# A change to a kernel

A Trainium2 kernel in raw Bass. Each change is traced through the code before it is run; then its result is given, and at the end why.

## The inputs

From the reference program:

~~~python
kernel_name = 'mk_xattn_seq_d4_seqx_r4_9c9aa0'
~~~

The reference program's inputs, by name, type and shape:

~~~text
x: float32 [8, 100, 512]
ctx_2048: float32 [8, 361, 512]
mask_BxS2_ik0: int32 [8, 361]
mask_Bx1xSxS2_ff0: float32 [8, 1, 100, 361]
L0_xattn_q_w: float32 [512, 512]
L0_xattn_q_b: float32 [512]
L0_xattn_kv_w: float32 [512, 1024]
L0_xattn_kv_b: float32 [1024]
L0_xattn_out_w: float32 [512, 512]
L0_xattn_out_b: float32 [512]
L0_xattn_postnorm_w: float32 [512]
L0_xattn_mlp_w1: float32 [512, 2048]
L0_xattn_mlp_b1: float32 [2048]
L0_xattn_mlp_w2: float32 [2048, 512]
L0_xattn_mlp_b2: float32 [512]
L1_xattn_ln1_w: float32 [512]
L1_xattn_ln1_b: float32 [512]
L1_xattn_ln2_w: float32 [512]
L1_xattn_ln2_b: float32 [512]
L1_xattn_maa_x: float32 [512]
L1_xattn_maa_w: float32 [512]
L1_xattn_maa_k: float32 [512]
L1_xattn_maa_v: float32 [512]
L1_xattn_maa_r: float32 [512]
L1_xattn_maa_g: float32 [512]
L1_xattn_maa_w1: float32 [512, 160]
L1_xattn_maa_w2: float32 [5, 32, 512]
L1_xattn_time_decay: float32 [512]
L1_xattn_decay_w1: float32 [512, 64]
L1_xattn_decay_w2: float32 [64, 512]
L1_xattn_faaaa: float32 [32, 16, 1]
L1_xattn_Wr: float32 [512, 512]
L1_xattn_Wk: float32 [512, 512]
L1_xattn_Wv: float32 [512, 512]
L1_xattn_Wg: float32 [512, 512]
L1_xattn_Wo: float32 [512, 512]
L1_xattn_gn_w: float32 [512]
L1_xattn_gn_b: float32 [512]
L1_xattn_fmaa_k: float32 [512]
L1_xattn_fmaa_r: float32 [512]
L1_xattn_fWk: float32 [512, 512]
L1_xattn_fWr: float32 [512, 512]
L1_xattn_fWv: float32 [512, 512]
L2_xattn_ln1_scale: float32 [512]
L2_xattn_ln1_offset: float32 [512]
L2_xattn_wq1: float32 [512, 2048]
L2_xattn_bq1: float32 [2048]
L2_xattn_wk1: float32 [512, 2048]
L2_xattn_bk1: float32 [2048]
L2_xattn_wv1: float32 [512, 2048]
L2_xattn_bv1: float32 [2048]
L2_xattn_wo1: float32 [2048, 512]
L2_xattn_bo1: float32 [512]
L2_xattn_bias_k1: float32 [1, 1, 16, 128]
L2_xattn_bias_v1: float32 [1, 1, 16, 128]
L2_xattn_ln2_scale: float32 [512]
L2_xattn_ln2_offset: float32 [512]
L2_xattn_wq2: float32 [512, 2048]
L2_xattn_bq2: float32 [2048]
L2_xattn_wk2: float32 [512, 2048]
L2_xattn_bk2: float32 [2048]
L2_xattn_wv2: float32 [512, 2048]
L2_xattn_bv2: float32 [2048]
L2_xattn_wo2: float32 [2048, 512]
L2_xattn_bo2: float32 [512]
L2_xattn_bias_k2: float32 [1, 1, 16, 128]
L2_xattn_bias_v2: float32 [1, 1, 16, 128]
L2_xattn_ln_mlp_scale: float32 [512]
L2_xattn_ln_mlp_offset: float32 [512]
L2_xattn_w_fc1: float32 [512, 2048]
L2_xattn_b_fc1: float32 [2048]
L2_xattn_w_fc2: float32 [2048, 512]
L2_xattn_b_fc2: float32 [512]
L3_xattn_Wq: float32 [512, 512]
L3_xattn_bq: float32 [512]
L3_xattn_Wk: float32 [512, 128]
L3_xattn_bk: float32 [128]
L3_xattn_Wv: float32 [512, 128]
L3_xattn_bv: float32 [128]
L3_xattn_Wo: float32 [512, 512]
L3_xattn_bo: float32 [512]
L3_xattn_gamma: float32 [512]
L3_xattn_beta: float32 [512]
~~~

## The kernel

This version passes the check below. Parts that the changes do not touch are left out, as marked.

~~~python
from contextlib import ExitStack
import concourse.bass as bass
from concourse import mybir
F32 = mybir.dt.float32
F32R = mybir.dt.float32r
I32 = mybir.dt.int32
ALU = mybir.AluOpType
ACT = mybir.ActivationFunctionType
AX = mybir.AxisListType
P = 128
B, L, D = 8, 100, 512
S = 361
KT = D // P
HALF = 4 * L
HALVES = B * L // HALF
MASKED = -1e30
# ... lines 17 to 22 left out
class Split:
    def __init__(self, ctx, nc, name, shape, side="left"):
        self.hi = ctx.enter_context(nc.sbuf_tensor(f"{name}_hi", shape, F32R, side=side))
        self.lo = ctx.enter_context(nc.sbuf_tensor(f"{name}_lo", shape, F32R, side=side))
    def round(self, act, cut, value):
        return act.activation(cut(self.hi), value, ACT.Copy)
    def rest(self, dve, cut, value):
        return dve.tensor_tensor(cut(self.lo), value, cut(self.hi).bitcast(F32), ALU.subtract)
# ... lines 31 to 33 left out
        self.hi, self.lo = parts.hi, parts.lo
def product(pe, out, a, b, cut_a, cut_b, start, stop):
    pe.matmul(out, cut_a(a.hi), cut_b(b.hi), start=start, stop=False)
    pe.matmul(out, cut_a(a.hi), cut_b(b.lo), start=False, stop=False)
    return pe.matmul(out, cut_a(a.lo), cut_b(b.hi), start=False, stop=stop)
def at(batch, events, event, back=0):
    return events * (batch + 2 - back) + event + 1
# ... lines 41 to 77 left out
def setup(nc, k, ins, ctx, pre):
    k.ident = ctx.enter_context(nc.sbuf_tensor("ident", [P, P], F32))
# ... lines 80 to 83 left out
    k.X = ctx.enter_context(nc.sbuf_tensor("X", [L, B, D], F32))
# ... lines 85 to 96 left out
    with ExitStack() as own:
# ... lines 98 to 100 left out
        ps_kv = own.enter_context(nc.psum_tensor("ps_kv_b", [P, KT], F32))
        ps = own.enter_context(nc.psum_tensor("ps_setup", [P, len(PARAM_TILES), P], F32))
# ... lines 103 to 114 left out
        def _(dve):
# ... lines 116 to 120 left out
            dve.tensor_copy(k.params[:, tile, first:first + n], ps_kv[:]).then_inc(copied, 1)
# ... lines 122 to 169 left out
        def _(pe):
# ... lines 171 to 175 left out
            for t in range(len(PARAM_TILES)):
                last = pe.transpose(ps[:, t, :], rows[:, t, :], k.ident[:])
            last.then_inc(turned, 1)
def load_tokens_of(sp, k, ins, b):
    whole = 3 * T0
    rest = S - whole
# ... lines 182 to 184 left out
    sp.dma_start(hcat[0:rest, 3, :], context[b, whole:S, :]).then_inc(k.tokens_loaded[b % 2], 16)
    sp.dma_start(hcat[rest:rest + L, 3, :], ins["x"][b]).then_inc(k.tokens_loaded[b % 2], 16)
def layer0_attention(nc, k, ins, ctx, attT):
# ... lines 188 to 216 left out
    BANKS = 2
    number = {tile: n for n, tile in enumerate(started)}
    def sem(name):
        return k.sems.take(name)
    with ExitStack() as own:
# ... lines 222 to 294 left out
        def _(sp):
# ... lines 296 to 298 left out
            def load_mask(b):
                if b:
                    sp.wait_ge(masked, b)
                sp.dma_start(mask_i[:], mask[b:b + 1, :].squeeze(0).partition_broadcast(L)).then_inc(mask_loaded, 16)
# ... lines 303 to 308 left out
            for b in range(B):
# ... lines 310 to 312 left out
                for part, src in (("hi", hT[b % 2].hi), ("lo", hT[b % 2].lo)):
                    sp.dma_start(k.ctxT[part][b].bitcast(F32), src[:, :, 0:S + 1].bitcast(F32)).then_inc(ctxT_stored[b % 2], 16)
# ... lines 315 to 330 left out
        def _(pool):
            k.sems.clear_ended(pool)
            for h in range(HEADS):
# ... lines 334 to 342 left out
                if 0 <= b < B:
                    pool.tensor_tensor(k.Y[:, b, :], k.X[:, b, :], k.out_rows["out_b"][:], ALU.add).then_inc(residual, 1)
# ... lines 345 to 437 left out
        def _(act):
            def evacuate(kind, b, j):
                s, src = b % 2, bank(kind, b, j)
                if kind == "t":
# ... lines 442 to 446 left out
                    hT[s].round(act, lambda y: y[:, j, :], src[:, 0:N0]).then_inc(rounded, 1)
# ... lines 448 to 465 left out
            for t in range(KT):
                act.wait_ge(kv_loaded[t], 16)
                for n, w in enumerate((keys_w, values_w)):
                    w.round(act, lambda y: y[:, t, :], kv_w[t % 2][:, n:2 * D:2]).then_inc(w_rounded, 1)
# ... lines 470 to 474 left out
            for g in range(HEADS + ATTEND):
# ... lines 476 to 488 left out
                if h >= 0 and h % H0 == H0 - 1:
                    b = h // H0
                    act.wait_ge(attended, QUADS * (b + 1))
                    act.activation(attT[:, :, b * L:(b + 1) * L], ps_att[:, 0:QUADS * L].rearrange("p (m l) -> p m l", l=L),
                                   ACT.Copy).then_inc(att_copied, 1)
        @block.vector
        def _(dve):
            def evacuate(kind, b, j):
                s, src = b % 2, bank(kind, b, j)
                if kind == "t":
                    dve.wait_ge(rounded, KT * b + j + 1)
                    hT[s].rest(dve, lambda y: y[:, j, :], src[:, 0:N0]).then_inc(rest_done, 1)
# ... lines 501 to 513 left out
                elif kind == "o":
                    dve.wait_ge(out_done, b + 1)
                    dve.wait_ge(residual, b + 1)
                    dve.tensor_tensor(k.Y[:, b, :], k.Y[:, b, :], src[0:L, :], ALU.add).then_inc(out_added, 1)
# ... lines 518 to 536 left out
            for s in range(2):
                dve.memset(mask_add[s][:, S:S + L], 0.0)
                last = dve.memset(mask_add[s][:, S + L:N0], MASKED)
            last.then_inc(prepared, 1)
            for t in range(KT):
                for n, w in enumerate((keys_w, values_w)):
                    dve.wait_ge(w_rounded, 2 * t + n + 1)
                    w.rest(dve, lambda y: y[:, t, :], kv_w[t % 2][:, n:2 * D:2]).then_inc(w_split, 1)
# ... lines 545 to 572 left out
class Tiles:
# ... lines 574 to 589 left out
        before = self.first[stage] + j - len(self.banks)
# ... lines 591 to 595 left out
    def wait_out(self, eng, stage, tiles=None):
        last = {}
# ... lines 598 to 609 left out
    for half in range(halves):
# ... lines 611 to 629 left out
def round_tiles(act, tiles, stage, split, whole, rounded):
    for j in range(2 * KT):
        half, t = divmod(j, KT)
        tiles.wait_out(act, stage, [j])
        split.round(act, lambda x: half_tokens(x, t, half), half_tokens(whole, t, half)).then_inc(rounded, 1)
def split_tiles(dve, split, whole, rounded):
    for j in range(2 * KT):
        half, t = divmod(j, KT)
# ... lines 638 to 643 left out
def norm_half_dve(dve, k, src, dst, stats, eps, half, n):
    sem = k.stat_sem
    for c in range(4):
        b = 4 * half + c
        last = dve.bn_stats(stats.six[:, b, :], src[:, b, :])
    last.then_inc(sem["summed"], 1)
    dve.wait_ge(sem["summed"], n + 1)
    for c in range(4):
        b = 4 * half + c
        last = dve.bn_aggr(stats.mean_var[:, b, :], stats.six[:, b, :])
    last.then_inc(sem["aggregated"], 1)
    dve.wait_ge(sem["aggregated"], n + 1)
    r = slice(4 * half, 4 * half + 4)
    dve.tensor_scalar(stats.shifted[:, r], stats.mean_var[:, r, 1], eps, None, ALU.add).then_inc(sem["shifted"], 1)
    dve.wait_ge(sem["inverted"], n + 1)
    for c in range(4):
        b = 4 * half + c
        dve.tensor_scalar(dst[:, b, :], src[:, b, :], stats.mean_var[:, b, 0:1], stats.inverse[:, b:b + 1],
                          ALU.subtract, ALU.mult).then_inc(sem["normed"], 1)
# ... lines 663 to 676 left out
def norm_features(nc, k, ctx, name, dst, scale, offset, eps, split=None, state=None, add_row=None, halves=HALVES,
# ... lines 678 to 682 left out
    with ExitStack() as own:
# ... lines 684 to 686 left out
        tiles = Tiles(k, name, psum_banks(nc, own, f"{name}_ps", 8), [("T", halves * KT, "ad")])
# ... lines 688 to 712 left out
        def _(pe):
            turn_tokens(pe, k, tiles, "T", N, lambda b: pe.wait_ge(k.stat_sem["normed"], 4 * n0 + b + 1), halves)
        @block.scalar
        def _(act):
            for j in tiles.mine("a", "T"):
                half, t = divmod(j, KT)
                tiles.wait_filled(act, "T", j)
                act.activation(tile_of(t, half), by_batch(tiles.bank("T", j)[:, 0:HALF]), ACT.Identity,
                               bias=column(k, offset, t), scale=column(k, scale, t)).then_inc(tiles.emptied["a"], 1)
            if split is not None:
                round_tiles(act, tiles, "T", split, dst, rounded)
        @block.vector
        def _(dve):
            for half in range(halves):
                norm_half_dve(dve, k, k.X, N, stats, eps, half, n0 + half)
            for j in tiles.mine("d", "T"):
                half, t = divmod(j, KT)
                tiles.wait_filled(dve, "T", j)
                dve.tensor_scalar(tile_of(t, half), by_batch(tiles.bank("T", j)[:, 0:HALF]), column(k, scale, t),
                                  column(k, offset, t), ALU.mult, ALU.add).then_inc(tiles.emptied["d"], 1)
# ... lines 733 to 760 left out
def mlp(nc, k, ctx, name, hT, w1, w2, bias1, func, first):
# ... lines 762 to 768 left out
    with ExitStack() as own:
        own.callback(k.sems.end_phase)
        up_w = Split(own, nc, f"{name}_up", [P, KT, F_MLP])
        down_w = Split(own, nc, f"{name}_down", [P, FT, D])
        staged = first.staged
        g = [own.enter_context(nc.sbuf_tensor(f"{name}_g{i}", [P, HALF], F32)) for i in range(2)]
        gT = [Split(own, nc, f"{name}_gT{i}", [P, CHUNK, HALF]) for i in range(2)]
# ... lines 776 to 793 left out
        def piece_of(kind, c):
            if kind == "up":
                cols = slice(c * CHUNK * P, (c + 1) * CHUNK * P)
# ... lines 797 to 863 left out
        def _(act):
            def round_piece(kind, c):
# ... lines 866 to 868 left out
                weight.round(act, cut, view(staged[n % STAGES])).then_inc(w_rounded, 1)
            def copy_sums(act, steps):
# ... lines 871 to 873 left out
                for m in range(0, KT, 2):
                    act.activation(staged[m][:, 0:HALF], sums[m][:, 0:HALF], ACT.Copy).then_inc(copied_act, 1)
            round_piece("up", 0)
            for step in range(STEPS):
# ... lines 878 to 882 left out
                for f in range(CHUNK):
# ... lines 884 to 892 left out
                    gT[step % 2].round(act, lambda x: x[:, f, :], g[n % 2][:]).then_inc(g_rounded, 1)
# ... lines 894 to 897 left out
        def _(dve):
            def split_piece(kind, c):
# ... lines 900 to 902 left out
                weight.rest(dve, cut, view(staged[n % STAGES])).then_inc(w_split, 1)
# ... lines 904 to 909 left out
            def add(b):
                dve.wait_ge(token_turned, b + 1)
                x = k.X[:, b, :]
                dve.tensor_tensor(x, x, token_bank(b)[0:L, :], ALU.add).then_inc(added, 1)
            split_piece("up", 0)
            for step in range(STEPS):
# ... lines 916 to 920 left out
                for f in range(CHUNK):
                    n = step * CHUNK + f
                    dve.wait_ge(g_rounded, n + 1)
                    gT[step % 2].rest(dve, lambda x: x[:, f, :], g[n % 2][:]).then_inc(g_split, 1)
                    if half > 0:
                        for b in ADD_AT.get((c, f), ()):
                            add(b)
# ... lines 928 to 930 left out
            for b in range(4, B):
                add(b)
def layer0_output(nc, k, ins, ctx, attT, split, prefetch):
    with ExitStack() as own:
# ... lines 935 to 938 left out
        last = B - 1
# ... lines 940 to 954 left out
        def _(pe):
            for t in range(KT):
                mm = pe.matmul(tiles.bank("out", 0)[0:L, :], attT[:, t, last * L:(last + 1) * L], out_w[:, t, :],
# ... lines 958 to 961 left out
        def _(pool):
            k.sems.clear_ended(pool)
            for half in range(HALVES):
                r = slice(4 * half, 4 * half + 4)
# ... lines 966 to 968 left out
            for b in range(B):
                pool.tensor_tensor(k.X[:, b, :], k.X[:, b, :], mlp_b2[:], ALU.add)
        @block.scalar
        def _(act):
            tiles.wait_out(act, "out")
            act.activation(square[:], Y[:, last, :], ACT.Square, accum_out=sum_squares[:, last:B]).then_inc(squared, 1)
            for j in tiles.mine("a", "hT"):
                tiles.wait_filled(act, "hT", j)
                act.activation(half_tokens(hT, j % KT, j // KT), tiles.bank("hT", j)[:, 0:HALF], ACT.Copy,
# ... lines 978 to 980 left out
        def _(dve):
            for half in range(HALVES):
                r = slice(4 * half, 4 * half + 4)
                if half:
                    tiles.wait_filled(dve, "out", 0)
                    dve.tensor_tensor(Y[:, last, :], Y[:, last, :], tiles.bank("out", 0)[0:L, :], ALU.add
                                      ).then_inc(tiles.emptied["d"], 1)
                    dve.wait_ge(squared, 1)
                dve.tensor_scalar(mean_square[:, r], sum_squares[:, r], 1.0 / D, 1e-6, ALU.mult, ALU.add
                                  ).then_inc(meaned, 1)
                dve.wait_ge(inverted, half + 1)
                for c in range(4):
                    b = 4 * half + c
                    dve.tensor_scalar(Y[:, b, :], Y[:, b, :], inverse[:, b:b + 1], None, ALU.mult
                                      ).then_inc(normed, 1)
            for j in tiles.mine("d", "hT"):
                tiles.wait_filled(dve, "hT", j)
                dve.tensor_scalar(half_tokens(hT, j % KT, j // KT), tiles.bank("hT", j)[:, 0:HALF],
                                  column(k, "L0_xattn_postnorm_w", j % KT), None, ALU.mult
                                  ).then_inc(tiles.emptied["d"], 1)
            split_tiles(dve, split, hT, rounded)
H1, N1 = 32, 16
# ... lines 1003 to 1005 left out
PREV = L + 1
def prev_tokens(t, tile, half, first):
    return t[:, tile, 4 * half:4 * half + 4, first:first + L]
def by_batch(ap):
    return ap.rearrange("p (b l) -> p b l", l=L)
# ... lines 1011 to 1018 left out
def copy_weight(tiles, engine, eng, stage, dst):
    for t in tiles.mine(engine, stage):
        tiles.wait_filled(eng, stage, t)
        if engine == "a":
            eng.activation(dst[:, t, :], tiles.bank(stage, t)[:], ACT.Copy).then_inc(tiles.emptied["a"], 1)
# ... lines 1024 to 1027 left out
        for half in range(HALVES):
# ... lines 1029 to 1036 left out
def layer1_mixing(nc, k, ins, ctx, xa, T):
    with ExitStack() as own:
# ... lines 1039 to 1041 left out
        def sem(name):
            return k.sems.take(name)
# ... lines 1044 to 1091 left out
        def _(pe):
            pe.wait_ge(small, 16)
            for half in range(HALVES):
                for part in range(2):
                    j = 2 * half + part
                    tiles.wait_free(pe, "t", j)
                    for t in range(KT):
                        if j == 0:
                            pe.wait_ge(first_mixed, t + 1)
                        rows = slice(0, P) if part == 0 else slice(P, P + F_MIX)
# ... lines 1102 to 1142 left out
        def _(act):
            for half in range(HALVES):
                for part in range(2):
                    j = 2 * half + part
                    tiles.wait_filled(act, "t", j)
                    dst = t_four if part == 0 else t_last
                    n = P if part == 0 else F_MIX
                    act.activation(dst[:, half * HALF:(half + 1) * HALF], tiles.bank("t", j)[0:n, 0:HALF], ACT.Tanh
                                   ).then_inc(tiles.emptied["a"], 1)
            def finish(n):
                f = BRANCHES[n]
                if f == "w":
# ... lines 1155 to 1159 left out
                    for j in range(2 * KT):
                        m, half = divmod(j, HALVES)
                        tiles.wait_filled(act, "decay2", j)
                        w = prev_tokens(T["w"], m, half, 1)
                        act.activation(w, by_batch(tiles.bank("decay2", j)[:, 0:HALF]), ACT.Exp,
# ... lines 1165 to 1167 left out
                else:
                    for j in range(2 * KT):
                        m, half = divmod(j, HALVES)
                        tiles.wait_filled(act, f"out_{f}", j)
                        act.activation(half_tokens(T[f], m, half), tiles.bank(f"out_{f}", j)[:, 0:HALF],
                                       ACT.Silu if f == "g" else ACT.Copy).then_inc(tiles.emptied["a"], 1)
# ... lines 1174 to 1178 left out
        def _(dve):
            dve.memset(w2[:], 0.0).then_inc(zeroed, 1)
            dve.memset(T["w"][:, :, :, 0], 0.0)
            for t in range(KT):
                dve.tensor_tensor(by_batch(sx[:, t, :]), xa[:, t, :, 0:L], xa[:, t, :, 1:PREV], ALU.subtract
                                  ).then_inc(differed, 1)
            for t in range(KT):
                dve.wait_ge(differed, t + 1)
                dve.scalar_tensor_tensor(by_batch(mixed[0][:, t, :]), by_batch(sx[:, t, :]),
                                         column(k, "L1_xattn_maa_x", t), xa[:, t, :, 1:PREV], ALU.mult, ALU.add
                                         ).then_inc(first_mixed, 1)
            for n, f in enumerate(BRANCHES):
                if f != "w":
                    copy_weight(tiles, "d", dve, f"W{f}", turned[(n - 1) % 2])
                if n == 1:
                    tiles.wait_out(dve, "t")
                for j in range(2 * KT):
                    m, half = divmod(j, HALVES)
                    tiles.wait_filled(dve, f"mix_{f}", j)
                    if n >= 2 and j == 0:
                        back = BRANCHES[n - 2]
                        tiles.wait_filled(dve, "decay1" if back == "w" else f"out_{back}",
                                          (HALVES if back == "w" else 2 * KT) - 1)
                    dve.scalar_tensor_tensor(half_tokens(mixed[(n + 1) % 2], m, half),
                                             tiles.bank(f"mix_{f}", j)[:, 0:HALF], column(k, f"L1_xattn_maa_{f}", m),
                                             half_tokens(sx, m, half), ALU.add, ALU.mult
                                             ).then_inc(tiles.emptied["d"], 1)
        @block.gpsimd
        def _(pool):
            k.sems.clear_ended(pool)
            for n, f in enumerate(BRANCHES):
                for j in range(2 * KT):
                    m, half = divmod(j, HALVES)
                    tiles.wait_out(pool, f"mix_{f}", [j])
                    dst = by_batch(half_tokens(mixed[(n + 1) % 2], m, half))
                    pool.tensor_tensor(dst, dst, prev_tokens(xa, m, half, 1), ALU.add).then_inc(completed, 1)
# ... lines 1215 to 1220 stand in the diff
            return own.enter_context(nc.sbuf_tensor(name, shape, F32))
        def sem(name):
# ... lines 1223 to 1236 stand in the diff
        built = sem("l1s_built")
        spread_dve, spread_act = sem("l1s_spread_dve"), sem("l1s_spread_act")
        blank, gather_built = sem("l1s_gather_blank"), sem("l1s_gather_built")
        spreaded = sem("l1s_spread")
        started = sem("l1s_started")
        keyed = sem("l1s_keyed")
        scanned = sem("l1s_scanned")
        received = sem("l1s_received")
        gathered = sem("l1s_gathered")
        y_copied = sem("l1s_y_copied")
# ... lines 1247 to 1252 stand in the diff
            for b in range(B):
                src = context[b, 2:2 + N1, :].rearrange("r d -> (r d)").rearrange("(k p t) -> p k t", p=P, t=N1)
                with nc.allow_non_contiguous_dma("64-byte rows of the starting state"):
                    sp.dma_start(start[:, :, b, :], src).then_inc(loaded, 16)
            prefetch(sp)
        @block.gpsimd
# ... lines 1259 to 1264 stand in the diff
                last = pool.tensor_copy(gather[:, t, t:P:N1], k.same_head[:, t:P:N1])
            last.then_inc(gather_built, 1)
            pool.sem_inc(received, 2 * N1)
            with pool.Fori(0, KT) as m:
                for t in range(N1):
                    if t == 0:
                        pool.wait_ge(r_copied, at(m, 1, 0))
                    pool.wait_ge(scanned, at(m, N1, t))
                    pool.wait_ge(gathered, at(m, N1, t - GATHER))
                    pool.tensor_tensor(rs[t % GATHER][:], by_batch(r_tile[:]),
                                       state[t % 2][:, :, 0:L], ALU.mult).then_inc(received, 1)
        @block.vector
        def _(dve):
            dve.sem_inc(keyed, 2 * N1)
            dve.sem_inc(scanned, 2 * N1)
            ident = k.ident[:].rearrange("p (h t) -> p h t", t=N1)
            dve.tensor_reduce(rows[:], k.ident[:].rearrange("p (h t) -> p t h", t=N1), AX.X, ALU.add)
            dve.tensor_reduce(k.head_of[:], ident, AX.X, ALU.add).then_inc(built, 1)
            dve.wait_ge(built, 1)
            dve.tensor_copy(k.same_head[:].rearrange("p (h t) -> p h t", t=N1),
# ... lines 1285 to 1291 stand in the diff
            last.then_inc(spread_dve, 1)
            with dve.Fori(0, KT) as m:
# ... lines 1294 to 1305 stand in the diff
                        dve.wait_ge(started, at(m, N1, u))
                        dve.wait_ge(received, at(m, N1, u - 2))
# ... lines 1308 to 1321 stand in the diff
            last.then_inc(spread_act, 1)
            act.wait_ge(loaded, 16 * B)
            with act.Fori(0, KT) as m:
# ... lines 1325 to 1332 stand in the diff
                               ps_y[:, :, 0:HALF], ACT.Copy).then_inc(y_copied, 1)
        @block.tensor
        def _(pe):
# ... lines 1336 to 1352 stand in the diff
                        u = t - GATHER
                        pe.wait_ge(received, at(m, N1, u))
                        if u == 0:
                            pe.wait_ge(y_copied, at(m, 1, -1))
                        for half in range(HALVES):
                            mm = pe.matmul(ps_y[:, half, 0:HALF], gather[:, u, :],
                                           rs[u % GATHER][:].rearrange("p b l -> p (b l)")[:, half * HALF:(half + 1) * HALF],
                                           start=(u == 0), stop=(u == N1 - 1))
                        mm.then_inc(gathered, 1)
def layer1_output(nc, k, ins, ctx, T, yT, natural, loaded):
    HEADS_P = P // N1
    GROUP_P = P // KT
    with ExitStack() as own:
        own.callback(k.sems.end_phase)
        def sb(name, shape):
            return own.enter_context(nc.sbuf_tensor(name, shape, F32))
        def sem(name):
            return k.sems.take(name)
        turned = sb("Wo_turned", [P, KT, D])
        head_mean = sb("head_mean", [P, P])
        gather_head = sb("gather_head", [P, GROUP_P])
        heads_wide = sb("heads_wide", [P, KT, GROUP_P])
# ... lines 1375 to 1384 left out
        keyed = sem("l1o_keyed")
# ... lines 1386 to 1394 left out
        def group(m):
            return slice(GROUP_P * m, GROUP_P * (m + 1))
        @block.tensor
        def _(pe):
# ... lines 1399 to 1403 left out
            for stage, weights, src, ready in (
                    ("own", k.same_head, own_key, lambda j: pe.wait_ge(keyed, j % KT + 1)),
# ... lines 1406 to 1429 left out
        def _(act):
            copy_weight(tiles, "a", act, "Wo", turned)
            tiles.wait_filled(act, "turn", 0)
            act.activation(spread_head[:], tiles.bank("turn", 0)[:, 0:P], ACT.Copy).then_inc(tiles.emptied["a"], 1)
# ... lines 1434 to 1446 left out
        def _(pool):
# ... lines 1448 to 1450 left out
            for j in range(2 * KT):
                tiles.wait_out(pool, "own", [j])
                pool.tensor_tensor(tile_of(yT, j), tile_of(yT, j), tile_of(square, j), ALU.add).then_inc(added, 1)
            for j in range(2 * KT):
                pool.wait_ge(offset, j + 1)
                pool.tensor_tensor(tile_of(yT, j), tile_of(yT, j), tile_of(T["g"], j), ALU.mult).then_inc(gated, 1)
        @block.vector
        def _(dve):
            dve.tensor_scalar(head_mean[:], k.same_head[:], 1.0 / N1, None, ALU.mult)
            for t in range(KT):
                dve.scalar_tensor_tensor(own_key[:, t, :], T["r"][:, t, :], column(k, "L1_xattn_faaaa", t),
                                         T["k"][:, t, :], ALU.mult, ALU.mult).then_inc(keyed, 1)
            dve.wait_ge(blank, 1)
            dve.tensor_scalar(gather_head[:, 0:HEADS_P], k.head_of[:], 1.0 / N1, None, ALU.mult)
            dve.tensor_copy(heads_wide[:, :, 0:HEADS_P], k.head_of[:].unsqueeze(1).broadcast_to([P, KT, HEADS_P])
                            ).then_inc(built, 1)
            for j in range(2 * KT):
                tiles.wait_filled(dve, "own", j)
                dve.tensor_tensor(tile_of(square, j), tiles.bank("own", j)[:, 0:HALF], tile_of(T["v"], j), ALU.mult
# ... lines 1470 to 1474 left out
            for half in range(HALVES):
                tiles.wait_out(dve, "var", [half])
                dve.reciprocal(inverse[:, half, :], deviation[:, half, :]).then_inc(inverted, 1)
                for m in range(KT):
                    j = half * KT + m
                    tiles.wait_filled(dve, "inv", j)
                    dve.tensor_tensor(tile_of(yT, j), tile_of(yT, j), tiles.bank("inv", j)[:, 0:HALF], ALU.mult
                                      ).then_inc(tiles.emptied["d"], 1)
            for b in range(B):
                tiles.wait_filled(dve, "out", b)
                dve.tensor_tensor(k.X[:, b, :], k.X[:, b, :], tiles.bank("out", b)[0:L, :], ALU.add
                                  ).then_inc(tiles.emptied["d"], 1)
def layer1_channel_mix(nc, k, ins, ctx, xc, natural, loaded):
    with ExitStack() as own:
# ... lines 1489 to 1491 left out
        def sem(name):
            return k.sems.take(name)
# ... lines 1494 to 1532 left out
        def _(pool):
            k.sems.clear_ended(pool)
            for j in range(2 * KT):
                tiles.wait_out(pool, "kk", [j])
                t = half_tokens(kk, j // HALVES, j % HALVES)
                pool.tensor_tensor(t, t, t, ALU.mult).then_inc(squared, 1)
            for b in range(B):
                tiles.wait_out(pool, "out", [b])
                pool.tensor_tensor(k.X[:, b, :], k.X[:, b, :], rr[:, b, :], ALU.add)
        @block.vector
        def _(dve):
            copy = lambda n: copy_weight(tiles, "d", dve, n, turned[n])
            for t in range(KT):
                dve.tensor_tensor(by_batch(sx[:, t, :]), xc[:, t, :, 0:L], xc[:, t, :, 1:PREV], ALU.subtract
# ... lines 1547 to 1549 left out
            for dst, mix in ((xk, "L1_xattn_fmaa_k"), (xr, "L1_xattn_fmaa_r")):
                for t in range(KT):
                    dve.scalar_tensor_tensor(by_batch(dst[:, t, :]), by_batch(sx[:, t, :]), column(k, mix, t),
                                             xc[:, t, :, 1:PREV], ALU.mult, ALU.add).then_inc(mixed, 1)
            copy("fWr")
            copy("fWv")
            for b in range(B):
                tiles.wait_filled(dve, "out", b)
                tiles.wait_out(dve, "rr", [b])
                dve.tensor_tensor(rr[:, b, :], rr[:, b, :], tiles.bank("out", b)[0:L, :], ALU.mult
# ... lines 1560 to 1563 left out
def layer1(nc, k, ins, ctx):
    with ExitStack() as own:
# ... lines 1566 to 1568 left out
        T = {f: sb(f"T_{f}", [P, KT, B * L]) for f in "rkvg"}
        T["w"] = sb("T_w", [P, KT, B, PREV])
        with ExitStack() as inner:
            xa = inner.enter_context(nc.sbuf_tensor("xa", [P, KT, B, PREV], F32))
            norm_features(nc, k, ctx, "ln1", xa, "L1_xattn_ln1_w", "L1_xattn_ln1_b", 1e-5, state=1)
            layer1_mixing(nc, k, ins, ctx, xa, T)
# ... lines 1575 to 1577 left out
        layer1_scan(nc, k, ins, ctx, T, yT, lambda sp: load_outputs(sp, Wo, ins["L1_xattn_Wo"], Wo_loaded))
        layer1_output(nc, k, ins, ctx, T, yT, Wo, Wo_loaded)
    with ExitStack() as own:
        xc = own.enter_context(nc.sbuf_tensor("xc", [P, KT, B, PREV], F32))
# ... lines 1582 to 1600 left out
def rows_of(t):
    return slice(t * P, min((t + 1) * P, ROWS2))
def columns_of(g):
    first, last = GROUPS2[g][0] * P, rows_of(GROUPS2[g][-1]).stop
    at = 0 if g % 2 == 0 else len(GROUPS2[0]) * P
    return slice(first, last), slice(at, at + last - first)
# ... lines 1607 to 1613 left out
class Arena:
# ... lines 1615 to 1618 left out
    def at(self, first, *shape, dt=F32):
        self.n += 1
        return self.nc.alloc_sbuf_tensor_at(f"{self.name}_{self.n}", [P, *shape], dt, offset=self.base + 4 * first)[:]
    def split(self, first, *shape):
# ... lines 1623 to 1626 left out
        parts.hi = self.at(first, *shape, dt=F32R)
        parts.lo = self.at(first + size, *shape, dt=F32R)
        return parts
ARENA2 = 22080
def layer2_attention(nc, k, ins, ctx, A, hraw):
# ... lines 1632 to 1637 left out
    def param(name, half, j=0):
        return column(k, f"L2_xattn_{name}{layer_of(half)}", j)
    scale = DH2 ** -0.5
    with ExitStack() as own:
# ... lines 1642 to 1646 left out
        def sem(name):
            return k.sems.take(f"{name}_layer2")
        Qp = sb("Qp", [P, KT, QUAD, ROWS2])
        W0 = Shared()
        W0.hi, W0.lo = [sb(f"W0_{part}", [P, (KT - 1) * H2 + P], F32R) for part in ("hi", "lo")]
# ... lines 1652 to 1696 left out
        bank = psum_banks(nc, own, "l2a_", 8)
# ... lines 1698 to 1706 left out
        v_rounded = sem("v_rounded2")
        v_split = sem("v_split2")
# ... lines 1709 to 1769 left out
        def _(sp):
# ... lines 1771 to 1773 left out
            def load_qk(half, p):
# ... lines 1775 to 1787 left out
                cols = slice(p * PAIR2, (p + 1) * PAIR2)
# ... lines 1789 to 1823 left out
            for half in range(STEPS):
# ... lines 1825 to 1828 left out
                if half == 0:
# ... lines 1830 to 1834 left out
                    sp.wait_ge(v_split, 1)
# ... lines 1836 to 1875 left out
        def _(pool):
# ... lines 1877 to 1881 left out
            def load_context(b):
# ... lines 1883 to 1895 left out
                for part, dst in (("hi", cT[s].hi), ("lo", cT[s].lo)):
                    pool.dma_start(dst, k.ctxT[part][b % B]).then_inc(ctx_loaded[s], 16)
                pool.wait_ge(ctx_padded, b + 1)
                for n in range(NT2):
                    first = 1 if n == 0 else 0
                    last = T2 if n < NT2 - 1 else T2 - 1
# ... lines 1902 to 1915 left out
            for half in range(STEPS):
                if half:
                    pool.wait_ge(h_made, KT * QUAD * half)
                for i in range(3):
                    last = pool.memset(probs[i][:, N2 - 1:N2], 0.0)
                last.then_inc(padded, 1)
# ... lines 1922 to 2133 left out
        def _(act):
            def round_h(half):
# ... lines 2136 to 2138 left out
                for t in range(KT):
                    act.activation(hT.hi[:, t, :], hraw[:, t, :], ACT.Copy).then_inc(h_hi, 1)
# ... lines 2141 to 2147 left out
            def round_q_w(half, h):
# ... lines 2149 to 2156 left out
                act.activation(Wq[h % 2].hi, staged_q[p % 2][:, :, j * DH2:(j + 1) * DH2], ACT.Copy).then_inc(q_w_hi, 1)
            def round_k_w(half, h):
# ... lines 2159 to 2164 left out
                act.activation(WkT[h % 2].hi, ps_w[h % 2][:], ACT.Copy).then_inc(k_w_hi, 1)
# ... lines 2166 to 2184 left out
            def round_tile(half, i):
# ... lines 2186 to 2193 left out
                act.activation(Qt[i % 2].hi[:, :, 0:rows.stop - rows.start], Qp[:, :, c, rows], ACT.Copy).then_inc(qt_hi, 1)
# ... lines 2195 to 2233 left out
            def round_context(b, n):
# ... lines 2235 to 2238 left out
                act.activation(c_hi[s][0:T2, n, :], c_raw[s][0:T2, n, :], ACT.Copy).then_inc(c_rounded, 1)
            def copy_piece(half, c, g, d):
# ... lines 2241 to 2244 left out
                act.activation(Qp[:, d, c, cols], ps_u[j % 3][:, 0:cols.stop - cols.start], ACT.Copy).then_inc(u_act, 1)
            def round_v_w(half, h):
# ... lines 2247 to 2252 left out
                act.activation(Wv[h % 2].hi, staged_v[p % 2][:, :, j * DH2:(j + 1) * DH2], ACT.Copy).then_inc(v_w_hi, 1)
            def round_o_w(half, h):
# ... lines 2255 to 2258 left out
                act.activation(Wo[h % 2].hi, staged_o[h % 2], ACT.Copy).then_inc(o_w_hi, 1)
# ... lines 2260 to 2280 left out
            act.activation(v_hi[0:H2], v_rows[0:H2, :, 2, :], ACT.Copy).then_inc(v_rounded, 1)
            for half in range(STEPS):
# ... lines 2283 to 2294 left out
                if half % HALVES == 0:
                    act.wait_ge(w0_reduced, H2 * (half // HALVES + 1))
                    act.activation(W0.hi[:, 0:KT * H2], W0_whole[:].rearrange("p k h -> p (k h)"), ACT.Copy).then_inc(w0_hi, 1)
# ... lines 2298 to 2305 left out
                act.activation(s0[:], ps_u[2][:, 0:QUAD * TILES2], ACT.Copy).then_inc(s0_ready, 1)
# ... lines 2307 to 2346 left out
        def _(dve):
# ... lines 2348 to 2362 left out
            def split_queries(half, h):
                dve.wait_ge(q_hi, H2 * half + h + 1)
                dve.scalar_tensor_tensor(q[h % 2].lo, ps_q[h % 2][:, 0:HALF], param("bq", half, h),
                                         q[h % 2].hi.bitcast(F32), ALU.add, ALU.subtract).then_inc(q_lo, 1)
            def copy_turned(half, h):
                H = H2 * half + h
                for m in range(1, KT, 2):
                    dve.wait_ge(qp_done, KT * H + m + 1)
                    dve.tensor_scalar(head_columns(Qp, h)[:, m], ps_p[m][:, 0:HALF].rearrange("p (b q) -> p b q", q=L),
                                      scale, None, ALU.mult).then_inc(qp_dve, 1)
            def reduce_w0(half, h):
                dve.wait_ge(w0_made, H2 * (half // HALVES) + h + 1)
                dve.tensor_reduce(W0_whole[:, :, h], product0[:], AX.X, ALU.add).then_inc(w0_reduced, 1)
# ... lines 2376 to 2396 left out
            def divide(half, i):
# ... lines 2398 to 2404 left out
                dve.tensor_scalar(x, x, inverse[0:rows, i:i + 1], None, ALU.mult).then_inc(scaled, 1)
# ... lines 2406 to 2437 left out
            def split_values(half, h):
                dve.wait_ge(o_hi, H2 * half + h + 1)
                dve.scalar_tensor_tensor(o[h % 2].lo, ps_o[h % 2][:, 0:HALF], param("bv", half, h),
                                         o[h % 2].hi.bitcast(F32), ALU.add, ALU.subtract).then_inc(o_lo, 1)
            def sum_next(half):
# ... lines 2443 to 2445 left out
                for c in range(QUAD):
                    last = dve.bn_stats(next_six[0:L, c, :], k.X[:, first_batch(half + 1) + c, :])
                last.then_inc(next_summed, 1)
            def shift_next(half):
                dve.wait_ge(next_summed, half + 1)
                for c in range(QUAD):
                    last = dve.bn_aggr(next_mean_var[0:L, c, :], next_six[0:L, c, :])
                last.then_inc(next_aggregated, 1)
                dve.wait_ge(next_aggregated, half + 1)
                dve.tensor_scalar(next_shifted[0:L], next_mean_var[0:L, :, 1], 1e-5, None, ALU.add).then_inc(next_ready, 1)
            def norm_next(half, c):
# ... lines 2457 to 2460 left out
                dve.tensor_scalar(next_rows[c % 2][0:L], k.X[:, first_batch(half + 1) + c, :], next_mean_var[0:L, c, 0:1],
                                  next_inverse[0:L, c:c + 1], ALU.subtract, ALU.mult).then_inc(next_normed, 1)
# ... lines 2463 to 2474 left out
            dve.wait_ge(v_rounded, 1)
            dve.tensor_tensor(v_lo[0:H2], v_rows[0:H2, :, 2, :], v_hi[0:H2].bitcast(F32), ALU.subtract).then_inc(v_split, 1)
            for half in range(STEPS):
# ... lines 2478 to 2532 left out
                for m in range(1, KT, 2):
                    dve.tensor_scalar(outT[:, m, :], ps_out[m][:, 0:HALF], param("bo", half, m), None, ALU.add).then_inc(out_dve, 1)
                for c in range(QUAD):
                    dve.wait_ge(token_turned, QUAD * half + c + 1)
                    x = k.X[:, first_batch(half) + c, :]
                    dve.tensor_tensor(x, x, ps_token[c][0:L, :], ALU.add).then_inc(added, 1)
def layer2(nc, k, ins, ctx):
# ... lines 2540 to 2544 left out
    with ExitStack() as own:
        hT = Split(own, nc, "l2_hTm", [P, KT, B * L])
        first = FirstPieces(nc, own, "l2mlp", ins["L2_xattn_w_fc1"], ins["L2_xattn_w_fc2"])
        with ExitStack() as inner:
            whole = inner.enter_context(nc.sbuf_tensor("l2_whole_m", [P, KT, B * L], F32))
# ... lines 2550 to 2557 left out
class Batch3:
# ... lines 2559 to 2561 left out
        sem = nc.alloc_semaphore
# ... lines 2563 to 2566 left out
        self.cT_parts = [sb(f"cT3_{part}", [P, KT, S]) for part in ("hi", "lo")]
# ... lines 2568 to 2580 left out
    def load_context(self, sp, k, b):
        for dst, part in zip(self.cT_parts, ("hi", "lo")):
            sp.dma_start(dst[:], k.ctxT[part][b][:, :, 0:S].bitcast(F32)).then_inc(self.cT_loaded, 16)
# ... lines 2584 to 2589 left out
    def spread_queries(self, pool, queries, b, m):
        rows = slice(R3 * m, R3 * (m + 1))
        for block_, part in enumerate((queries.hi, queries.hi, queries.lo)):
# ... lines 2593 to 2595 left out
            pool.tensor_tensor(
# ... lines 2597 to 2599 left out
                ALU.mult).then_inc(self.headed, 1)
# ... lines 2601 to 2605 left out
        mm = pe.matmul(bank[:, 0:N3], self.Wk[:, t, :], self.cT[b % 2][:, t, :], start=(t == 0), stop=(t == KT - 1))
# ... lines 2607 to 2609 left out
        j, half = divmod(piece, 2)
# ... lines 2611 to 2623 left out
    def round_keys(self, act, b):
        act.wait_ge(self.keys_copied, b + 1)
        act.activation(self.keys_hi[:], self.keysT[:], ACT.Copy).then_inc(self.keys_rounded, 1)
# ... lines 2627 to 2637 left out
    def copy_values(self, dve, bank, b, e):
# ... lines 2639 to 2642 left out
        for j in range(NT3):
            last = dve.tensor_tensor(self.values[b % 2][:, j, :, e, e * DH3:(e + 1) * DH3], src[:, j, :, e, :],
                                     bias[:, :, e, :], ALU.add)
        if e == 1:
            last.then_inc(self.values_copied, 1)
EARLY3 = 2
def layer3_queries(nc, k, ins, ctx, queries, batch):
    with ExitStack() as own:
# ... lines 2651 to 2656 left out
        bank = psum_banks(nc, own, "l3q_work", 1)[0]
# ... lines 2658 to 2672 left out
        def _(pool):
            k.sems.clear_ended(pool)
            for s in range(2):
# ... lines 2676 to 2678 left out
                last = pool.memset(batch.mask_add[s][:, S:N3], MASKED)
            last.then_inc(batch.padded, 1)
# ... lines 2681 to 2727 left out
        def _(dve):
# ... lines 2729 to 2734 left out
            dve.tensor_scalar(batch.head_rows[:], k.head_of[:], DH3 ** -0.5, None, ALU.mult).then_inc(batch.rows_ready, 1)
# ... lines 2736 to 2755 left out
def layer3_attention(nc, k, ins, ctx, queries, batch, attT, later):
    BLOCKS = 3
    PAIRS = KV3 // 2
    R = 2 * DH3
# ... lines 2760 to 2765 left out
    PIECES = 2 * NT3
# ... lines 2767 to 2776 left out
    with ExitStack() as own:
# ... lines 2778 to 2780 left out
        def sem(name):
            return k.sems.take(name)
# ... lines 2783 to 2837 left out
        def _(pe):
# ... lines 2839 to 2857 left out
            def attend(b, e, piece):
                j, part = divmod(piece, 2)
# ... lines 2860 to 2891 left out
        def _(act):
            for h in range(HEADS + TURN):
# ... lines 2894 to 2898 left out
                if x >= 0 and x % 2 == 0:
# ... lines 2900 to 2902 left out
                    act.activation(probsT_of(x), ps_turned[x % 2][0:T3, 0:NT3 * L].rearrange("p (j l) -> p j l", j=NT3),
                                   ACT.Copy).then_inc(copied_act, 1)
# ... lines 2905 to 2913 left out
        def _(dve):
# ... lines 2915 to 2922 left out
            for h in range(HEADS + DIVIDE + 2 * Q3):
                b, x = divmod(h, H3)
                if h < HEADS:
# ... lines 2926 to 2930 left out
                    dve.tensor_tensor_reduce(probs[h % PROBS][:], ps_scores[h % SCORES][0:L, 0:N3], mask_add[b % 2][:],
                                             -1.0, 3e38, ALU.add, ALU.min, neg_max[:, x:x + 1]).then_inc(shifted, 1)
# ... lines 2933 to 2948 left out
def layer3_output(nc, k, ins, ctx, attT, out, later):
    with ExitStack() as own:
# ... lines 2951 to 2953 left out
        def sem(name):
            return k.sems.take(name)
# ... lines 2956 to 2978 left out
        def _(pool):
            k.sems.clear_ended(pool)
            pool.wait_ge(loaded, LOADS * 16)
            for b in range(B):
                pool.tensor_tensor(Y[:, b, :], k.X[:, b, :], rows["bo"][:], ALU.add).then_inc(residual, 1)
            for half in range(HALVES):
                invert_half_pool(pool, k, stats, half, n0 + half)
                for c in range(4):
                    b = 4 * half + c
                    pool.wait_ge(scaled, b + 1)
                    pool.tensor_tensor(Y[:, b, :], Y[:, b, :], rows["beta"][:], ALU.add).then_inc(offset, 1)
        @block.vector
        def _(dve):
            for half in range(HALVES):
# ... lines 2993 to 3000 left out
                for c in range(4):
                    b = 4 * half + c
                    dve.wait_ge(k.stat_sem["normed"], 4 * n0 + b + 1)
                    dve.tensor_tensor(Y[:, b, :], Y[:, b, :], rows["gamma"][:], ALU.mult).then_inc(scaled, 1)
# ... lines 3005 to 3060 left out
~~~

## The check

Each version is built for the chip and then run in the instruction-level simulator with its race detector on. The run must end, and the outputs must be finite and agree with the reference within bounds. A version can fail by a data race, a semaphore race, a deadlock, NaN or inf, wrong values, a read of memory that it has not written, or a refusal by the build. The simulator fills memory that was never written with NaN and refuses most reads of bytes that still belong to an earlier tile.

## Change 1, to the kernel above

~~~diff
--- before.py
+++ after.py
@@ -1215,6 +1215,10 @@
 def layer1_scan(nc, k, ins, ctx, T, yT, prefetch):
     context = ins["ctx_2048"]
     GATHER = 4
+    BANKS = [0, 1, 2] * 5 + [1]
+    PIECES = (slice(0, 512), slice(512, B * PREV))
+    def last_in_banks(t):
+        return max(u for u in range(t - N1, t) if BANKS[u % N1] == BANKS[t])
     with ExitStack() as own:
         own.callback(k.sems.end_phase)
         def sb(name, shape):
@@ -1223,14 +1227,13 @@
             return k.sems.take(name)
         start = sb("start_state", [P, KT, B, N1])
         spread = own.enter_context(nc.sbuf_tensor("spread", [P, N1, P], F32R))
-        v = Split(own, nc, "v_split", [P, KT, B * L])
+        v = Split(own, nc, "v_split", [P, KT, B, PREV])
         gather = sb("gather", [P, N1, P])
         rows = sb("row_in_head", [P, N1])
         state = [sb(f"state{i}", [P, B, PREV]) for i in range(2)]
         rs = [sb(f"rs{i}", [P, B, L]) for i in range(GATHER)]
         r_tile = sb("r_tile", [P, B * L])
-        ps_v = own.enter_context(nc.psum_tensor("ps_v", [P, HALVES, 512], F32))
-        ps_kv = [own.enter_context(nc.psum_tensor(f"ps_kv{i}", [P, 1024], F32)) for i in range(2)]
+        ps_kv = [own.enter_context(nc.psum_tensor(f"ps_kv{i}", [P, 1024], F32)) for i in range(3)]
         kv = [t[:, 0:B * PREV].rearrange("p (b l) -> p b l", l=PREV) for t in ps_kv]
         ps_y = own.enter_context(nc.psum_tensor("ps_y", [P, HALVES, 512], F32))
         loaded = sem("l1s_loaded")
@@ -1247,6 +1250,7 @@
         r_copied = sem("l1s_r_copied")
         v_rounded = sem("l1s_v_rounded")
         v_split = sem("l1s_v_split")
+        v_padded = sem("l1s_v_padded")
         block = own.enter_context(nc.Block())
         @block.sync
         def _(sp):
@@ -1259,6 +1263,9 @@
         def _(pool):
             k.sems.clear_ended(pool)
             pool.memset(gather[:], 0.0).then_inc(blank, 1)
+            for part in (v.hi, v.lo):
+                last = pool.memset(part[:, :, :, 0].bitcast(F32), 0.0)
+            last.then_inc(v_padded, 1)
             pool.wait_ge(blank, 1)
             pool.wait_ge(built, 2)
             for t in range(N1):
@@ -1285,7 +1292,7 @@
                             k.head_of[:].unsqueeze(2).broadcast_to([P, P // N1, N1])).then_inc(built, 1)
             for t in range(KT):
                 dve.wait_ge(v_rounded, t + 1)
-                v.rest(dve, lambda x: x[:, t, :], T["v"][:, t, :]).then_inc(v_split, 1)
+                v.rest(dve, lambda x: x[:, t, :, 1:PREV], by_batch(T["v"][:, t, :])).then_inc(v_split, 1)
             dve.wait_ge(built, 2)
             for t in range(0, N1, 2):
                 last = dve.tensor_scalar(spread[:, t, :], k.same_head[:], rows[:, t:t + 1], None, ALU.mult)
@@ -1294,12 +1301,9 @@
                 for t in range(N1 + 1):
                     if t < N1:
                         dve.wait_ge(spreaded, at(m, N1, t))
-                        dve.wait_ge(scanned, at(m, N1, t - 2))
-                        dve.tensor_tensor(
-                            kv[t % 2][:, :, 1:PREV].rearrange("p (h b) l -> p h b l", h=HALVES),
-                            ps_v[:, :, 0:HALF].rearrange("p h (b l) -> p h b l", l=L),
-                            T["k"][:, bass.ds(m, 1), :].squeeze(1).rearrange("p (h b l) -> p h b l", h=HALVES, l=L),
-                            ALU.mult).then_inc(keyed, 1)
+                        spread_v = kv[BANKS[t]][:, :, 1:PREV]
+                        dve.tensor_tensor(spread_v, spread_v, by_batch(T["k"][:, bass.ds(m, 1), :].squeeze(1)),
+                                          ALU.mult).then_inc(keyed, 1)
                     if t > 0:
                         u = t - 1
                         dve.wait_ge(keyed, at(m, N1, u))
@@ -1308,14 +1312,14 @@
                         dve.tensor_tensor_scan(
                             state[u % 2][:].rearrange("p b l -> p (b l)"),
                             T["w"][:, bass.ds(m, 1), :, :].squeeze(1).rearrange("p b l -> p (b l)"),
-                            ps_kv[u % 2][:, 0:B * PREV], 0.0, ALU.mult, ALU.add).then_inc(scanned, 1)
+                            ps_kv[BANKS[u]][:, 0:B * PREV], 0.0, ALU.mult, ALU.add).then_inc(scanned, 1)
         @block.scalar
         def _(act):
             act.sem_inc(started, 2 * N1)
             act.sem_inc(y_copied, 2)
             act.sem_inc(r_copied, 2)
             for t in range(KT):
-                v.round(act, lambda x: x[:, t, :], T["v"][:, t, :]).then_inc(v_rounded, 1)
+                v.round(act, lambda x: x[:, t, :, 1:PREV], by_batch(T["v"][:, t, :])).then_inc(v_rounded, 1)
             act.wait_ge(built, 2)
             for t in range(1, N1, 2):
                 last = act.activation(spread[:, t, :], k.same_head[:], ACT.Copy, scale=rows[:, t:t + 1])
@@ -1325,8 +1329,8 @@
                 act.wait_ge(received, at(m, N1, -1))
                 act.activation(r_tile[:], T["r"][:, bass.ds(m, 1), :].squeeze(1), ACT.Copy).then_inc(r_copied, 1)
                 for t in range(N1):
-                    act.wait_ge(keyed, at(m, N1, t))
-                    act.activation(kv[t % 2][:, :, 0], start[:, bass.ds(m, 1), :, t].squeeze(1), ACT.Copy
+                    act.wait_ge(spreaded, at(m, N1, t))
+                    act.activation(kv[BANKS[t]][:, :, 0], start[:, bass.ds(m, 1), :, t].squeeze(1), ACT.Copy
                                    ).then_inc(started, 1)
                 act.wait_ge(gathered, at(m, N1, N1 - 1))
                 act.activation(yT[:, bass.ds(m, 1), :].squeeze(1).rearrange("p (h n) -> p h n", h=HALVES),
@@ -1336,17 +1340,19 @@
             pe.sem_inc(spreaded, 2 * N1)
             pe.sem_inc(gathered, 2 * N1)
             pe.wait_ge(v_split, KT)
+            pe.wait_ge(v_padded, 1)
             pe.wait_ge(spread_dve, 1)
             pe.wait_ge(spread_act, 1)
             pe.wait_ge(gather_built, 1)
             with pe.Fori(0, KT) as m:
                 for t in range(N1 + GATHER):
                     if t < N1:
-                        pe.wait_ge(keyed, at(m, N1, t - 1))
+                        pe.wait_ge(scanned, at(m, N1, last_in_banks(t)))
                         for part in (v.hi, v.lo):
-                            for half in range(HALVES):
-                                mm = pe.matmul(ps_v[:, half, 0:HALF], spread[:, t, :],
-                                               part[:, bass.ds(m, 1), half * HALF:(half + 1) * HALF].squeeze(1),
+                            flat = part[:].rearrange("p m b l -> p m (b l)")
+                            for piece in PIECES:
+                                mm = pe.matmul(ps_kv[BANKS[t]][:, piece], spread[:, t, :],
+                                               flat[:, bass.ds(m, 1), piece].squeeze(1),
                                                start=(part is v.hi), stop=(part is v.lo))
                         mm.then_inc(spreaded, 1)
                     if t >= GATHER:
~~~

### Trace

1. Hunks in order:
   - Adds `BANKS` (16 entries), `PIECES` = 0:512 and 512:808, and `last_in_banks`.
   - `v` becomes `[P, KT, B, PREV]`. `ps_v` goes, and `ps_kv` grows from two tiles to three.
   - Takes semaphore `v_padded`.
   - Pool zeroes column 0 of `v.hi` and `v.lo`.
   - DVE's `v.rest` targets columns 1:PREV.
   - The DVE multiply works in place in `kv[BANKS[t]]` and loses `wait_ge(scanned, at(m, N1, t - 2))`.
   - The scan reads `ps_kv[BANKS[u]]`.
   - ACT's `v.round` targets columns 1:PREV.
   - ACT's start-state write waits on `spreaded` instead of `keyed`.
   - PE waits on `v_padded`, waits on `scanned` instead of `keyed`, and writes `ps_kv` directly.

2. Space. One `[P, 1024]` F32 tile is 4096 bytes, or two banks. Three make six banks, and `ps_y` with 2 × 512 words adds two, for eight. The old sum was 2 + 4 + 2 = 8. In SBUF each half of `v` grows from 4·800·4 = 12800 to 4·808·4 = 12928 bytes, 256 bytes in all. The growth is small.

3. Matmul shapes. `kv` uses 8·101 = 808 columns. Piece 0:512 fills the first bank exactly, and 512:808 is 296 columns in the second. No output crosses a bank. The flattened `(b l)` view is contiguous, so the moving slices have 512 and 296 elements and match the outputs. Flags: hi/piece 0 start, hi/piece 1 start, lo/piece 0 accumulate, lo/piece 1 accumulate. Each piece has its own bank, so the second start clears nothing of the first. The sums survive.

4. Who writes column 0 of `v` before PE reads it? `pool.memset(part[:, :, :, 0].bitcast(F32), 0.0)` runs for hi and lo, the last one increments `v_padded`, and PE has `pe.wait_ge(v_padded, 1)`. Both memsets touch SBUF, which Pool may write. Each Pool core takes its own share of hi before its share of lo, and completion of the lo memset needs all eight cores, so hi is complete too. Columns 1:PREV come from ACT and DVE. DVE's rest waits for `v_rounded`, and PE waits for `v_split` at KT. `by_batch(T["v"][:, t, :])` is `[P, 8, 100]` and so is the destination. Nothing unwritten is read.

5. Bank reuse on PE. `BANKS` is 0,1,2,...,0,1,2,1. For t=0 the candidates are -1→1, -2→2, -3→1, -4→0, so the wait is for scan -4. At m=0 this is 16·2 - 4 + 1 = 29, met by the initial 32. For t=1 the last user is -1 (value 32 at m=0), for t=2 it is -2. For t=7 it is 4 (value 37). For t=14 it is 11, and for t=15, bank tile 1, it is 13. At m=1, t=1 waits for 48, the previous trip's final scan. The scan of u itself waits for `keyed(u)` and `started(u)`, so when it is done, both the multiply and the start write into that tile are done. The removed DVE wait is covered through `spreaded`, which PE posts only after `scanned`.

6. Can this stop? DVE's order is multiply 14, scan 13, multiply 15, scan 14. Multiply 15 needs PE's t=15, which needs scan 13, already issued before it. Scan 13 needs `received` 11, which needs `gathered` 7, issued by PE at t=11, before t=15. At t=3 PE needs scan 0, which DVE issues at its t=1. At m=1, t=1 needs scan 15 of m=0. That requires `received` 13, then `gathered` 9, which PE issued at t=13 of the earlier trip. No cycle.

7. Operands of the multiply: `spread_v` in PSUM, `T["k"]` in SBUF, output in PSUM as F32. One tensor input from PSUM is within the rule. In-place reading and writing is element for element, and the result is the same product as before. The scan reads one PSUM input as before.

8. Column 0 of `kv`. PE now writes all 808 columns, zeros in column 0 of each batch. ACT then writes the start state there. It needs PE first, which `act.wait_ge(spreaded, at(m, N1, t))` gives, and the scan waits for `started(t)`. By bytes alone the final contents are right: DVE holds columns 1..100 of each batch, ACT column 0.

9. What orders ACT and DVE within one tile? DVE: `dve.wait_ge(spreaded, at(m, N1, t))`, then read and write `kv[BANKS[t]][:, :, 1:PREV]`. ACT: `act.wait_ge(spreaded, at(m, N1, t))`, then write `kv[BANKS[t]][:, :, 0]`. Both are released by the same increment. At m=0, t=0 both wait for 33 and both use `ps_kv[0]`, two banks, on all 128 partitions. DVE walks words 1..807 skipping batch starts; ACT writes words 0, 101, 202, 303, 404, 505 in the first bank and 606, 707 in the second. DVE's stream of 800 elements takes far longer than ACT's eight, so overlap is normal.

10. Is there another order between them? ACT's earlier instruction in the trip copies `r_tile` and waits on `received` of the last trip, which says nothing of multiply t. DVE waits for `started(t)` only before the scan, after the multiply has been issued. The old ACT line `act.wait_ge(keyed, at(m, N1, t))` was exactly the edge from multiply to start write, and it is gone. At t=7 both wait for 40, at t=15 for 48: the same picture each time.

11. Does disjointness of bytes save it? The Trainium skill's "PSUM — Partial Sum Buffer" page says that two engines on the same bank and quadrant collide even at disjoint columns, ScalarE against VectorE included. It adds that colliding reads return wrong data and colliding writes are mostly dropped. The check's race detector plausibly treats a shared bank in this way.

12. Remaining places. PE's matmul for t+1 goes to another tile, for example 1 while 0 is multiplied. At t=15 PE writes tile 1 after scan 13, while scan 14 uses tile 2. `ps_y` keeps its own banks and its `y_copied` wait. The increment totals per trip for `spreaded`, `keyed`, `scanned` and `started` remain 16.

13. Weighing: data values, bank reuse, padding and liveness close. The one open pair is ACT's start write against DVE's in-place multiply in the same two banks, from the first trip on, with nothing ordering them. A PSUM bank conflict is the expected first failure. The doubt is only whether the detector counts banks or bytes.

Verdict before the run: it fails with a data race (chance of passing: 27 in 100).

### Result

The version failed with a data race.

~~~text
PsumBankConflict: PSUM bank conflict (core 0): DVE READ(ps_kv0) and the earlier Activation WRITE(ps_kv0) both use PSUM bank 0, partitions 0-31, and nothing orders them: the earlier instruction is Activation instruction #508 and engine DVE is only synchronized with Activation instructions through #506.
Prior Instruction I-8478 : ACT Activation out=[dt.float32@ps_kv0_set:[[1024, 128], [101, 8]]] in=[dt.float32@start_state_set:R[Activation_tmp_8476][[512, 128], [16, 8]], 0, 1, 0] func=ActivationFunctionType.Copy  update:S[l1s_started]++1
Current Instruction I-8292 : DVE TensorTensor out=[dt.float32@ps_kv0_set+1:[[1024, 128], [101, 8], [1, 100]]] in=[dt.float32@ps_kv0_set+1:[[1024, 128], [101, 8], [1, 100]], dt.float32@T_k_set:R[DVE_tmp_8297][[3200, 128], [1, 800]]] op=AluOpType.mult  update:S[l1s_keyed]++1
~~~

## Why change 1 failed

Another version passed the same check. Against the failing version:

~~~diff
--- before.py
+++ after.py
@@ -1329,7 +1329,7 @@
                 act.wait_ge(received, at(m, N1, -1))
                 act.activation(r_tile[:], T["r"][:, bass.ds(m, 1), :].squeeze(1), ACT.Copy).then_inc(r_copied, 1)
                 for t in range(N1):
-                    act.wait_ge(spreaded, at(m, N1, t))
+                    act.wait_ge(keyed, at(m, N1, t))
                     act.activation(kv[BANKS[t]][:, :, 0], start[:, bass.ds(m, 1), :, t].squeeze(1), ACT.Copy
                                    ).then_inc(started, 1)
                 act.wait_ge(gathered, at(m, N1, N1 - 1))
~~~

ACT writes column 0 of `kv[BANKS[t]]` and DVE multiplies columns 1:PREV of the same tile in place. After the change both wait for one thing: `act.wait_ge(spreaded, at(m, N1, t))` and `dve.wait_ge(spreaded, at(m, N1, t))`. At m=0, t=0 both are released by `spreaded` 33. In the reported run ACT's write to `ps_kv0` (#508) came first. DVE, synchronized with Activation only through #506, then read bank 0. Its `started` wait comes only after the multiply, before the scan.

The bytes are disjoint: the printed patterns start at +0 and at +1, with a step of 101. The deciding rule, in the message and on the Trainium skill's PSUM page, is bank × 32-partition quadrant. Word 0 and words 1 to 100 lie in one bank.

The repair line `act.wait_ge(keyed, at(m, N1, t))` restores the edge that the passing kernel had. ACT writes after multiply t, the scan follows through `started(t)`, and PE's next write to that tile follows through `scanned`. It cures the fault rather than silencing the check. A chip would be harmed when the accesses overlap: the skill page reports `PSUM_COLLISION`, mostly wrong data for colliding reads and mostly dropped colliding writes, ScalarE against VectorE at disjoint columns included. That run was not run on a chip.

The trace in hindsight. Steps 9 and 10 decided it: one `spreaded` value, 33 at the first slot, releases both engines, and no other wait orders them. Step 11 called it only plausible that the detector "treats a shared bank in this way"; that was a guess, and the message settles it. The reuse values in step 5 (29, 37, 48), the batch starts in step 9 and the 256 bytes in step 2 hold. No second fault was named. The repaired version's pass supports the bank reuse, padding and liveness arguments in the simulator only.

To carry over. When a change moves an elementwise operation in place into a PSUM tile that a second engine also writes, check that a wait orders the two engines per bank and quadrant. Disjoint columns and a shared release semaphore do not order them.
